# A change to a kernel

A Trainium2 kernel in raw Bass. Each change is traced through the code before it is run; then its result is given, and at the end why.

## The inputs

From the reference program:

~~~python
kernel_name = 'mk_conv_attn_hybrid_d2_conv_nchw256_r4_d4c63b'
~~~

The reference program's inputs, by name, type and shape:

~~~text
x: float32 [4, 64, 16, 16]
L0_conv_proj1_w: float32 [64, 64]
L0_conv_proj1_b: float32 [64]
L0_conv_conv0_w: float32 [64, 1, 5, 5]
L0_conv_conv0_b: float32 [64]
L0_conv_inproj_w: float32 [64, 64]
L0_conv_inproj_b: float32 [64]
L0_conv_dw_w: float32 [64, 1, 3, 3]
L0_conv_dw_b: float32 [64]
L0_conv_ln_g: float32 [64]
L0_conv_ln_b: float32 [64]
L0_conv_off_w: float32 [64, 144]
L0_conv_off_b: float32 [144]
L0_conv_mask_w: float32 [64, 72]
L0_conv_mask_b: float32 [72]
L0_conv_outproj_w: float32 [64, 64]
L0_conv_outproj_b: float32 [64]
L0_conv_conv_w: float32 [64, 64]
L0_conv_conv_b: float32 [64]
L0_conv_proj2_w: float32 [64, 64]
L0_conv_proj2_b: float32 [64]
L1_attn_att_w: float32 [192]
L1_attn_z_w: float32 [64, 128]
L1_attn_z_b: float32 [64]
L1_attn_r_w: float32 [64, 128]
L1_attn_r_b: float32 [64]
L1_attn_f_w: float32 [64, 128]
L1_attn_f_b: float32 [64]
L1_ffn_router_w: float32 [8, 64]
L1_ffn_w1: float32 [8, 64, 64]
L1_ffn_b1: float32 [8, 64]
L1_ffn_w2: float32 [8, 64, 64]
L1_ffn_b2: float32 [8, 64]
~~~

## The kernel

This version passes the check below. Parts that the changes do not touch are left out, as marked.

~~~python
import math
from contextlib import ExitStack
import concourse.bass as bass
from concourse import mybir
ALU = mybir.AluOpType
ACT = mybir.ActivationFunctionType
AX_X = mybir.AxisListType.X
F32 = mybir.dt.float32
BF16 = mybir.dt.bfloat16
I32 = mybir.dt.int32
P = 128
B, C, H, W = 4, 64, 16, 16
BL = 2
BH = B // BL
HW = H * W
N = BL * HW
IT = HW // P
G, GC, K3 = 8, 8, 3
NPT = K3 * K3
XL = 4
XQ = W // XL
XG = XL * G
VW = XL * C
OM = 3 * G * NPT
E = 8
EP = E // 2
# ... lines 27 to 33 left out
TILE = 32
TG = P // TILE
PE5, PE3 = 20, 9
AR = 3
POOLED = (3, 4)
# ... lines 39 to 45 stand in the diff
    ("proj1", P), ("w5", 25), ("w3", 9), ("b_proj1", 1), ("b_conv0", 1), ("b_dw", 1), ("g_ln", 1), ("b_ln", 1),
    ("eps", 1), ("one", 1), ("minus_one", 1), ("b_proj2", 1), ("b_outproj", 1), ("b_conv", 1), ("wb", 1), ("wc", 1),
    ("b_z", 1), ("b_r", 1), ("b_f", 1), ("b1", EP), ("later", 2), ("ident2", C),
    ("ident", P), ("wa", BH), ("center", P), ("mean", P),
# ... lines 50 to 55 left out
COL = {}
# ... lines 57 to 61 left out
CUTS = [0, COL["ident"][0], COL["inproj"][0], COL["outproj_t"][0], COL["w1"][0], NCOL]
def conv_attn_moe(nc, A_x, A_w, v_dram, out):
    ctx = ExitStack()
    with ctx:
        def sb(name, shape, dt=F32):
            return ctx.enter_context(nc.sbuf_tensor(name, shape, dt))
        def sem(name):
            return ctx.enter_context(nc.semaphore(name))
        wts = sb("wts", [P, NCOL])
        def w(name, a=0, b=None, p0=0, p1=P):
            at, width = COL[name]
            return wts[p0:p1, at + a:at + (width if b is None else b)]
        def half(bh):
            return bh * 64, bh * 64 + 64
# ... lines 76 to 78 left out
        ident4 = sb("ident4", [P, TILE])
        center4 = sb("center4", [P, 2, C])
        cenh = sb("cenh", [P, P])
        w_oc = sb("w_oc", [P, P])
# ... lines 83 to 95 stand in the diff
        h_dense = sb("h_dense", [P, BL, VWX, H, XQ])
        b_dwc = sb("b_dwc", [P, 1])
# ... lines 98 to 112 left out
        over_sum = sb("over_sum", [P, BL])
        far = sb("far", [1, BL], I32)
        ym = sb("ym", [P, BL, K3, NPT * XG])
        terms = sb("terms", [P, BL, K3, K3, NPT * XG])
# ... lines 117 to 140 left out
        def late(*shape, place="prod"):
            size = 1
            for n in shape:
                size *= n
            whole = (prod[:, :, :, :, :].rearrange("p b y x c -> p b (y x c)") if place == "prod"
                     else terms[:, :, :, :, :].rearrange("p b x y c -> p b (x y c)"))
            assert taken[place] + size <= whole.shape[2]
            flat = whole[:, :, taken[place]:taken[place] + size]
            taken[place] += size
            return flat if len(shape) == 1 else flat.rearrange("p b (a n) -> p b a n", a=shape[0])
        t0 = late(HW, place="terms")
        xh = late(HW, place="terms")
        q = late(HW, place="terms")
# ... lines 154 to 160 stand in the diff
        zt = late(HW)
        rt = late(HW)
        ft = late(HW)
        rx_ = late(HW)
        fz_ = late(HW)
        gsum = late(HW)
        sq2 = late(HW)
# ... lines 168 to 173 stand in the diff
        h_act = prod[:, :, :, :, :].rearrange("p b y x c -> p b (y x c)")[:, :, 0:EP * BH * HW].rearrange(
            "p b (e n) -> p b e n", e=EP)
        h_cmb = late(2, BH * HW)
# ... lines 177 to 184 left out
        NT = IT * BH
# ... lines 186 to 189 left out
        p1 = sb("p1", [P, BL, NT, E])
# ... lines 191 to 194 left out
        k2 = sb("k2", [P, BL, NT])
        p2 = sb("p2", [P, BL, NT, E])
        both = sb("both", [P, BL, NT, E])
        apart = sb("apart", [P, BL, NT, E])
        gap = sb("gap", [P, BL, NT])
# ... lines 200 to 209 stand in the diff
        x_loaded = sem("x_loaded")
        pads_zero = sem("pads_zero")
        zeros_set = sem("zeros_set")
        edges_cleared = sem("edges_cleared")
        ones_set = sem("ones_set")
        idle_set = sem("idle_set")
# ... lines 216 to 219 left out
        diag3_set = sem("diag3_set")
        cenh_set = sem("cenh_set")
# ... lines 222 to 227 stand in the diff
        acc5_step = sem("acc5_step")
        taps5_done = sem("taps5_done")
# ... lines 230 to 236 left out
        h_ready = sem("h_ready")
        h_copied = sem("h_copied")
# ... lines 239 to 244 stand in the diff
        sq1_done = sem("sq1_done")
        var1_done = sem("var1_done")
# ... lines 247 to 262 left out
        a5_copied = sem("a5_copied")
# ... lines 264 to 270 left out
        over_done = sem("over_done")
        over_total = sem("over_total")
        far_set = sem("far_set")
        a5_done = sem("a5_done")
        prod_done = sem("prod_done")
# ... lines 276 to 282 left out
        d2_done = sem("d2_done")
# ... lines 284 to 286 left out
        sq2_done = sem("sq2_done")
        var2_done = sem("var2_done")
        ln2_done = sem("ln2_done")
        rstd2_done = sem("rstd2_done")
        xh_done = sem("xh_done")
# ... lines 292 to 310 left out
        z_done = sem("z_done")
        f_done = sem("f_done")
# ... lines 313 to 319 stand in the diff
        ln3_done = sem("ln3_done")
        rstd3_done = sem("rstd3_done")
        x2_done = sem("x2_done")
        base_done = sem("base_done")
        route_done = sem("route_done")
        rsub_done = sem("rsub_done")
# ... lines 326 to 330 left out
        combT_copied = sem("combT_copied")
        hid_done = sem("hid_done")
        gelu_done = sem("gelu_done")
        spread_done = sem("spread_done")
        hcmb_done = sem("hcmb_done")
# ... lines 336 to 338 left out
        w_loaded = [sem(f"w_loaded{i}") for i in range(len(CUTS) - 1)]
# ... lines 340 to 360 left out
        def row_group(r):
            return r * TILE, r * TILE + TILE
# ... lines 363 to 370 left out
        def tap3_banks(bl, first, last):
            at = QB * (1 - bl)
# ... lines 373 to 379 left out
        def hid_out(bl, ep, bh):
            at = ep % 2 * HW
            return bank(bl, bh)[:, at:at + HW]
        def hid_in(bl, ep):
            at = ep % 2 * HW
            return ps[:, bl * QB:bl * QB + BH, at:at + HW]
# ... lines 386 to 392 stand in the diff
        def slab_pair(bl, half_):
            first = SLAB_BANKS[2 * half_]
            return ps[:, first:first + 2, bl * VW:(bl + 1) * VW]
# ... lines 396 to 407 left out
        def a5_rows(bl, first, last):
            i, at = (0, first) if first < AR else (1, first - AR)
# ... lines 410 to 413 left out
        def _(sp):
            sp.dma_start(x_in[:, :, :], A_x).then_inc(x_loaded, 16)
            for i in (1, 3):
                sp.dma_start(wts[:, CUTS[i]:CUTS[i + 1]], A_w[:, CUTS[i]:CUTS[i + 1]]).then_inc(w_loaded[i], 16)
            sp.wait_ge(zeros_set, 1)
            for dy in FETCHED:
                for bh in range(BH):
                    e0, e1 = edge_rows(bh, dy)
# ... lines 422 to 427 stand in the diff
                    for bh in range(BH):
                        d0, d1_ = inner_rows(bh, dy)
                        s0 = d0 + (dy - K5 // 2) * XQ
                        sp.dma_start(v_win[d0:d1_, bl, dy, :], v_tok[s0:s0 + d1_ - d0, bl, :]).then_inc(
                            (v_above if dy < K5 // 2 else v_below)[bl], 16)
            for bl in range(BL):
                for bh in range(BH):
                    p0, p1_ = half(bh)
                    inside = v_blocks[BL * bh + bl, :, 2:2 + H, :].rearrange("q y n -> y q n")
                    sp.dma_start(inside, v_tok[p0:p1_, bl, :]).then_inc(v_stored[bl], 16)
            for bl in range(BL):
                sp.wait_ge(v_stored[bl], 16 * BH)
# ... lines 440 to 444 left out
        def _(pool):
# ... lines 446 to 468 left out
            g.tensor_scalar(cenh[:, :], w("center"), 0.5, None, ALU.mult).then_inc(cenh_set, 1)
            g.tensor_scalar(xb[:, :, :], x_in[:, :, :], w("b_proj2"), None, ALU.add).then_inc(xb_ready, 1)
            pool.wait_ge(w_loaded[2], 16)
            left = w("b_row", p1=PARTS)
            for i in range(PARTS - 1):
# ... lines 474 to 477 left out
                g.tensor_scalar(b_row_rest[:, i, :], b_row_part[:, i, :], w("later", i, i + 1, 0, PARTS), None,
                                ALU.mult).then_inc(b_row_step, 1)
                pool.wait_ge(b_row_step, 3 * i + 2)
                g.tensor_tensor(b_row_rest[:, i, :], b_row_rest[:, i, :], left, ALU.add).then_inc(b_row_step, 1)
                left = b_row_rest[:, i, :]
# ... lines 483 to 490 stand in the diff
                    pool.wait_ge(b2_step, 2 * i)
                g.tensor_copy(b2_parts[:, i, :], left).then_inc(b2_step, 1)
                if i < PARTS - 1:
                    pool.wait_ge(b2_step, 2 * i + 1)
                    g.tensor_tensor(b2_rest[:, i, :], left, b2_parts[:, i, :], ALU.subtract).then_inc(b2_step, 1)
                    left = b2_rest[:, i, :]
            pool.wait_ge(ones_set, 4)
# ... lines 498 to 502 left out
            def products(bl, dy):
# ... lines 504 to 506 left out
                weights = a5_rows_sb[:, bl, dy - AR, :].rearrange("p (d x) -> p d x", d=K5)
                g.tensor_tensor(prod[:, bl, dy, :, :].rearrange("p d (x c) -> p d x c", c=GC), win,
                                weights.unsqueeze(3).broadcast_to([P, K5, XG, GC]),
                                ALU.mult).then_inc(pool_prod_done, 1)
            def near_terms(bl):
                pool.wait_ge(ym_done, K3 * (bl + 1))
                pool.wait_ge(near_x_done, bl + 1)
                g.tensor_tensor(terms[:, bl, 1, :, :], ym[:, bl, :, :],
                                near_hat[:, bl, :].unsqueeze(1).broadcast_to([P, K3, NPT * XG]),
                                ALU.mult).then_inc(near_term_done, 1)
            near_terms(0)
            near_terms(1)
            for bl in range(BL):
# ... lines 520 to 526 stand in the diff
                    pool.wait_ge(v_stored[bl], 16 * BH)
# ... lines 528 to 536 left out
                    def hats(dst, axis, coordinate):
                        at = wts[:, bass.ds(g0 + coordinate, 1)].broadcast_to([P, NPT * XG])
# ... lines 539 to 581 left out
            for bl in range(BL):
                pool.wait_ge(prinv_done, bl + 1)
                g.tensor_copy(inv_tok[:, bl, :, :, :], prinv[:, bl, :, :].unsqueeze(3).broadcast_to([P, IT, BH, C])
# ... lines 585 to 593 stand in the diff
            LN_EXP = "natural_log_exp_and_others"
            act.dma_start(wts[:, CUTS[0]:CUTS[1]], A_w[:, CUTS[0]:CUTS[1]]).then_inc(w_loaded[0], 16)
            for i in (2, 4):
                act.dma_start(wts[:, CUTS[i]:CUTS[i + 1]], A_w[:, CUTS[i]:CUTS[i + 1]]).then_inc(w_loaded[i], 16)
            a.preload_act_table(ACT.Gelu)
            act.wait_ge(w_loaded[0], 16)
            act.wait_ge(pads_zero, 1)
            for bl in range(BL):
                act.wait_ge(proj1_done, bl + 1)
                a.activation(upad[:, bl, 2:2 + H, 2:2 + W], grid(bank(bl, 0)[:, 0:HW]), ACT.Gelu,
                             bias=w("b_proj1")).then_inc(u_ready, 1)
            a.preload_act_table_set(LN_EXP)
# ... lines 606 to 619 stand in the diff
                             hpad[:, bl, 1:1 + H, 1:1 + W].rearrange("p y (q x) -> p x y q", x=XL), ACT.Copy).then_inc(h_copied, 1)
            for bl in range(BL):
                act.wait_ge(taps3_done, bl + 1)
                a.activation(by_tap3[:, bl, 0:TG // 2, :], tap3_banks(bl, 0, TG // 2), ACT.Copy).then_inc(out3_act, 1)
            def square(bl, src, dst, ready, done, bias=0.0):
                act.wait_ge(ready, bl + 1)
                a.activation(dst[:, bl, :], src, ACT.Square, bias=bias).then_inc(done, 1)
            def inverse_std(bl, log, dst, ready, between, done, src=None):
                act.wait_ge(ready, bl + 1)
                a.activation(log[:, bl, :], bank(bl, 1)[:, HW:2 * HW] if src is None else src, ACT.Ln,
                             bias=w("eps")).then_inc(between, 1)
                act.wait_ge(between, bl + 1)
                a.activation(dst[:, bl, :], log[:, bl, :], ACT.Exp, scale=-0.5).then_inc(done, 1)
# ... lines 633 to 682 left out
            def softmax_exp(bl):
                act.wait_ge(nbias_done, bl + 1)
                for bh in range(BH):
                    for it in range(IT):
                        a.activation(pr[:, bl, bh * IT + it, :], bank(bl, bh)[:, it * HW:(it + 1) * HW], ACT.Exp,
                                     bias=nbias[:, bl, it, bh:bh + 1],
                                     accum_out=prsum[:, bl, it, bh:bh + 1]).then_inc(exp_done, 1)
            def copy_turned(bl, bh):
                act.wait_ge(pT_done, BH * bl + bh + 1)
                a.activation(prT[:, bl, bh, :], bank(bl, bh), ACT.Copy).then_inc(pT_copied_act, 1)
            def copy_inverse(bl):
                act.wait_ge(inv_row_done, bl + 1)
                a.activation(inv_row[:, bl, :], bank(bl, 0)[:, 0:HW], ACT.Copy).then_inc(inv_row_copied, 1)
            def gates(bl):
                act.wait_ge(gates_done, 2 * bl + 1)
                a.activation(rt[:, bl, :], bank(bl, 3)[:, HW:2 * HW], ACT.Tanh, bias=half_rf[:, 0:1],
                             scale=0.5).then_inc(r_done, 1)
                a.activation(zt[:, bl, :], bank(bl, 3)[:, 0:HW], ACT.Tanh, bias=w("b_z")).then_inc(z_done, 1)
# ... lines 701 to 711 stand in the diff
            copy_a5(1)
            copy_slabs(0, 0)
# ... lines 714 to 723 stand in the diff
            softmax_exp(1)
# ... lines 725 to 746 left out
        def _(dve):
# ... lines 748 to 764 left out
            def add_taps(bl):
                dve.wait_ge(conv5_done, bl + 1)
                dve.wait_ge(acc5_step, (bl + 1) * (K5 * K5 - PE5))
                v.tensor_tensor(hpad[:, bl, 1:1 + H, 1:1 + W], grid(h_ps(bl)), grid(acc5[:, bl, :]),
                                ALU.add).then_inc(h_ready, 1)
# ... lines 770 to 778 left out
            for bl in range(BL):
                dve.wait_ge(taps3_done, bl + 1)
# ... lines 781 to 787 stand in the diff
            normed1(1)
            for bl in range(BL):
                dve.wait_ge(v_done, bl + 1)
                v.tensor_copy(v_tok[:, bl, :], bank(bl, 0)[:, 0:CELLS]).then_inc(v_copied, 1)
# ... lines 792 to 831 left out
            def products(bl, dy):
                if dy == K5 // 2:
                    dve.wait_ge(v_copied, bl + 1)
# ... lines 835 to 837 left out
                win = window(bl, dy)
# ... lines 839 to 847 stand in the diff
                v.tensor_tensor(samp[:, bl, :].rearrange("p (x c) -> p x c", c=GC),
                                close_ps(bl).rearrange("p (x c) -> p x c", c=GC),
                                rsum[:, bl, :].unsqueeze(2).broadcast_to([P, XG, GC]), ALU.mult).then_inc(samp_done, 1)
            def gate_u(bl):
                dve.wait_ge(attn0_done, bl + 1)
                dve.wait_ge(u_ready, bl + 1)
                dve.wait_ge(combos_copied, 1)
                v.scalar_tensor_tensor(out=grid(zu[:, bl, :]), in0=grid(bank(bl, 2)[:, 0:HW]), scalar=b_oc[:, 0:1],
                                       in1=upad[:, bl, 2:2 + H, 2:2 + W], op0=ALU.add,
                                       op1=ALU.mult).then_inc(zu_done, 1)
# ... lines 858 to 861 left out
            def normed2(bl):
                dve.wait_ge(rstd2_done, bl + 1)
                v.tensor_tensor(xh[:, bl, :], bank(bl, 1)[:, 0:HW], rstd2[:, bl, :], ALU.mult).then_inc(xh_done, 1)
                dve.wait_ge(xh_done, bl + 1)
                v.tensor_scalar(q[:, bl, :], xh[:, bl, :], w("wc"), w("wb"), ALU.mult, ALU.add).then_inc(q_done, 1)
# ... lines 867 to 891 left out
            def scale_att(bl):
                dve.wait_ge(att_done, bl + 1)
                dve.wait_ge(inv_row_copied, bl + 1)
                v.tensor_tensor(att[:, bl, :], bank(bl, 2)[:, HW:2 * HW], inv_row[:, bl, :],
                                ALU.mult).then_inc(att_scaled, 1)
            def gated(bl):
                dve.wait_ge(r_done, bl + 1)
                v.scalar_tensor_tensor(out=rx_[:, bl, :], in0=rt[:, bl, :], scalar=0.5, in1=xh[:, bl, :], op0=ALU.mult,
                                       op1=ALU.mult).then_inc(rx_done, 1)
                dve.wait_ge(rx_done, bl + 1)
                dve.wait_ge(t0h_done, bl + 1)
                v.tensor_tensor(gsum[:, bl, :], rx_[:, bl, :], t0h[:, bl, :], ALU.add).then_inc(gsum_done, 1)
                dve.wait_ge(z_done, bl + 1)
# ... lines 905 to 914 stand in the diff
            softmax(0)
# ... lines 916 to 923 left out
            for bl in range(BL):
# ... lines 925 to 932 stand in the diff
            inverse_sums(1)
# ... lines 934 to 937 left out
            gate_u(0)
# ... lines 939 to 946 stand in the diff
            copy_turned(0, 0)
# ... lines 948 to 956 left out
            def routed(build, *outside):
# ... lines 958 to 963 left out
                steps[0] += 1
# ... lines 965 to 971 stand in the diff
            rank = w("rank").unsqueeze(1).broadcast_to([P, NT, E])
            routed(lambda b: v.tensor_reduce(rmax[:, b, :], logits(b), AX_X, ALU.max), route_done)
            for bl in range(BL):
                dve.wait_ge(route_step[bl], 1)
                v.tensor_tensor(rsub[:, bl, :, :], logits(bl), over_e(rmax, bl), ALU.subtract).then_inc(rsub_done, 1)
# ... lines 977 to 1000 left out
            routed(lambda b: v.tensor_copy(cparts[:, b, :, 1, :], crest[:, b, :, :]))
            for bl in range(BL):
                dve.wait_ge(route_step[bl], steps[0])
                v.tensor_tensor(cparts[:, bl, :, 2, :], crest[:, bl, :, :], cparts[:, bl, :, 1, :],
                                ALU.subtract).then_inc(comb_done, 1)
# ... lines 1006 to 1012 stand in the diff
                dve.wait_ge(spread_done, n + 1)
                if n >= 4:
                    dve.wait_ge(y_done, n - 3)
                v.tensor_tensor(h_cmb[:, bl, ep % 2, :], h_act[:, bl, ep, :], spread_bank(n),
                                ALU.mult).then_inc(hcmb_done, 1)
            for bl in range(BL):
                dve.wait_ge(base_done, bl + 1)
                dve.wait_ge(y_done, 2 * EP - 2 + 2 * bl)
                v.tensor_tensor(res[:, bl, :], bank(bl, 3)[:, 0:HW], base_out[:, bl, :], ALU.add).then_inc(res_done, 1)
        @block.tensor
        def _(pe):
            def mm(out_, lhsT, rhs, start=True, stop=True):
                return nc.tensor.matmul(out_, lhsT, rhs, start=start, stop=stop, skip_group_check=True)
            def keep_warm(n, into):
                for _ in range(n):
                    mm(into, idle[:, 0:P], idle[:, :])
# ... lines 1029 to 1052 left out
            def conv3(bl):
                pe.wait_ge(h_ready, bl + 1)
                for first in range(0, PE3, TG):
                    for r in range(TG):
                        p0, p1_ = row_group(r)
# ... lines 1058 to 1062 left out
            def sum_taps3(bl):
# ... lines 1064 to 1066 left out
                for part in range(2):
                    for bh in range(BH):
                        o0, o1 = half(bh)
                        last = mm(d1_ps(bl)[o0:o1, :].rearrange("p (x n) -> p n x", x=XL), center4[:, part, :],
# ... lines 1071 to 1085 stand in the diff
            def values(bl):
                pe.wait_ge(h_copied, bl + 1)
                pe.wait_ge(halo_copied, 2 * bl + 2)
                for part, (e0, e1) in enumerate(((2, 2 + XL), (0, 2), (2 + XL, VWX))):
                    mm(bank(bl, 0)[:, e0 * C:e1 * C].rearrange("p (x c) -> p x c", c=C), ones[:, part, :],
                       b_row[:, 0:C].unsqueeze(1).broadcast_to([PARTS, e1 - e0, C]), part == 0, False)
                for e in range(VWX):
                    for bh in range(BH):
                        p0, p1_ = half(bh)
# ... lines 1095 to 1103 left out
            def offsets(bl):
                pe.wait_ge(x1_done, bl + 1)
                for kind in (2, 1, 0):
                    for xl in range(XL):
                        for bh in range(BH):
                            p0, p1_ = half(bh)
                            into = om_ps(bl, kind).rearrange("p (q x g) -> p q x g", x=XL, g=G)[p0:p1_, :, xl, :]
                            last = mm(into, tokens(x1, bl, bh, xl),
                                      w("offmask", kind * NPT * G, (kind + 1) * NPT * G, p0, p1_), False, True)
                    if kind == 2:
                        last.then_inc(mask_done, 1)
                last.then_inc(off_done, 1)
# ... lines 1116 to 1126 stand in the diff
            sum_taps3(1)
            pe.wait_ge(w_loaded[2], 16)
            pe.wait_ge(ones_set, 4)
            pe.wait_ge(b_row_step, 3 * PARTS - 2)
# ... lines 1131 to 1141 left out
            def window_weights(bl):
# ... lines 1143 to 1147 left out
                for jx in order:
# ... lines 1149 to 1152 left out
                    for jy in range(K3):
# ... lines 1154 to 1158 left out
                        if jy:
                            last = mm(a5_rows(bl, AR, AR + jy)[:, :, jx:jx + K3, :], unit, term[:, cut:K3],
# ... lines 1161 to 1170 stand in the diff
                    pe.wait_ge(pool_prod_done, len(POOLED) + POOLED.index(dy) + 1)
                else:
                    pe.wait_ge(prod_done, PRODUCT_ORDER.index((1, dy)) + 1)
                for dx in range(K5):
                    n = at * K5 + dx
                    o0, o1 = row_group(n % TG)
                    for r in range(TG):
                        p0, p1_ = row_group(r)
# ... lines 1179 to 1188 left out
            def sum_slabs(bl):
                pe.wait_ge(a5_copied, BL)
                pe.wait_ge(slabs_act, bl + 1)
                pe.wait_ge(slabs_dve, bl + 1)
                for r in range(TG):
                    o0, o1 = row_group(r)
                    last = mm(close_ps(bl)[o0:o1, :], ident4[:, :], by_slab[:, bl, r, :])
# ... lines 1196 to 1202 stand in the diff
                pe.wait_ge(slow_done, bl + 1)
                for xl in range(XL):
                    for bh in range(BH):
                        p0, p1_ = half(bh)
                        last = mm(turned_ps(bl)[p0:p1_, xl * 64:xl * 64 + 64], samp[p0:p1_, bl, xl * C:(xl + 1) * C],
                                  w("ident2", p0=p0, p1=p1_))
                last.then_inc(sT_done, 1)
            def project(bl):
                pe.wait_ge(sT_copied, bl + 1)
                mm(bank(bl, 2)[:, 0:HW], w_oc[:, :], samp_t[:, bl, :]).then_inc(attn0_done, 1)
# ... lines 1213 to 1218 stand in the diff
                mm(bank(bl, 1)[:, HW:2 * HW], w("mean"), tile[:, bl, :]).then_inc(done, 1)
            def scores(bl, it):
                if it == 0:
                    pe.wait_ge(q_done, bl + 1)
                    pe.wait_ge(t0_copied, bl + 1)
                for m in range(2):
                    for bh in range(BH):
                        p0, p1_ = half(bh)
                        o0, o1 = half(m)
                        c0 = it * P + m * 64
# ... lines 1229 to 1254 left out
            def attend(bl):
# ... lines 1256 to 1258 left out
                for jt in range(IT):
                    for bh in range(BH):
                        p0, p1_ = half(bh)
# ... lines 1262 to 1269 stand in the diff
                pe.wait_ge(nbias_done, bl + 1)
# ... lines 1271 to 1276 left out
            def centre3(bl):
# ... lines 1278 to 1313 stand in the diff
            turn(1, 0)
# ... lines 1315 to 1318 left out
            forget_x(1)
# ... lines 1320 to 1331 stand in the diff
                for it in range(IT):
                    at = NT * E + it * BH
                    last = mm(bank(bl, 2)[:, at:at + BH], rstd3[:, bl, it * P:(it + 1) * P], w("ident")[:, 0:P:C])
                last.then_inc(rstd_turned, 1)
            def hidden(pair, bl):
# ... lines 1337 to 1340 left out
                for ep in (2 * pair, 2 * pair + 1):
                    for bh in range(BH):
                        p0, p1_ = half(bh)
                        at = (ep * BH + bh) * P
                        last = mm(hid_out(bl, ep, bh), w("w1", at, at + P, p0, p1_), x2[p0:p1_, bl, :])
# ... lines 1346 to 1376 stand in the diff
                for bh in range(BH):
                    p0, p1_ = half(bh)
                    last = mm(bank(bl, 3)[p0:p1_, 0:HW], w("w2", ep * C, (ep + 1) * C),
                              h_cmb[:, bl, ep % 2, bh * HW:(bh + 1) * HW], False, ep == EP - 1)
# ... lines 1381 to 1389 stand in the diff
            hidden(0, 0)
            hidden(0, 1)
# ... lines 1392 to 1412 stand in the diff
    import numpy as np
# ... lines 1414 to 1468 left out
    for bh in range(BH):
# ... lines 1470 to 1474 left out
    pick = np.zeros((P, EP, 2, C), np.float32)
# ... lines 1476 to 1506 left out
~~~

## The check

Each version is built for the chip and then run in the instruction-level simulator with its race detector on. The run must end, and the outputs must be finite and agree with the reference within bounds. A version can fail by a data race, a semaphore race, a deadlock, NaN or inf, wrong values, a read of memory that it has not written, or a refusal by the build. The simulator fills memory that was never written with NaN and refuses most reads of bytes that still belong to an earlier tile.

## Change 1, to the kernel above

~~~diff
--- before.py
+++ after.py
@@ -39,7 +39,7 @@
 VECTOR_ROWS = (2, 0, 1)
 PRODUCT_ORDER = tuple((bl, dy) for bl in range(BL) for dy in VECTOR_ROWS)
 FETCHED = (3, 0, 4, 1)
-WARM = {"projection": 8, "conv5": 2, "weights": 3, "close_l0": 2, "route": 4}
+WARM = {"projection": 8, "conv5": 2,  "route": 4}
 QB = 4
 PARTS = 3
 FIELDS = [
@@ -83,13 +83,14 @@
         b_oc = sb("b_oc", [P, 1])
         w2c = sb("w2c", [P, P])
         half_rf = sb("half_rf", [P, 2])
-        pick_b = sb("pick_b", [PARTS * E, EP * P], BF16)
+        pick_b = sb("pick_b", [2 * TILE, EP * P], BF16)
         ident_b = sb("ident_b", [P, P], BF16)
         b_row = sb("b_row", [PARTS, C + OM], BF16)
         b_row_rest = sb("b_row_rest", [PARTS, 2, C + OM])
         b_row_part = sb("b_row_part", [PARTS, 2, C + OM], BF16)
         b2_parts = sb("b2_parts", [PARTS * E, PARTS, C], BF16)
         b2_rest = sb("b2_rest", [PARTS * E, 2, C])
+        b2_stack = sb("b2_stack", [PARTS * TILE, C], BF16)
         upad = sb("upad", [P, BL, UP, UP])
         acc5 = sb("acc5", [P, BL, HW])
         hpad = sb("hpad", [P, BL, HP, HP])
@@ -154,7 +155,6 @@
         t0h = late(HW, place="terms")
         base_out = late(HW, place="terms")
         xh_tok = late(IT, P, place="terms")
-        t2 = late(HW, place="terms")
         pr = late(BH * IT, HW)
         prT = late(BH, IT * HW)
         att = late(HW)
@@ -168,6 +168,7 @@
         lnv2 = late(HW)
         rstd2 = late(HW)
         sq3 = late(HW)
+        fz_half = late(HW, place="terms")
         lnv3 = late(HW, place="terms")
         rstd3 = late(HW, place="terms")
         x2 = late(HW, place="terms")
@@ -200,10 +201,11 @@
         lead = sb("lead", [P, BL, NT])
         tilt = sb("tilt", [P, BL, NT, E])
         router_c = sb("router_c", [P, BH * E])
+        router_h = sb("router_h", [P, BH * E])
         comb = sb("comb", [P, BL, NT, E])
         crest = sb("crest", [P, BL, NT, E])
-        cparts = sb("cparts", [P, BL, NT, PARTS, E], BF16)
-        comb_t = sb("comb_t", [PARTS * E, BL, BH * HW], BF16)
+        cparts = sb("cparts", [P, BL, NT, TILE // E, E], BF16)
+        comb_t = sb("comb_t", [PARTS * TILE, BL, BH * HW], BF16)
         ps = ctx.enter_context(nc.psum_tensor("ps", [P, BL * QB, 512], F32))
         def bank(bl, i):
             return ps[:, bl * QB + i, :]
@@ -222,6 +224,8 @@
         half_set = sem("half_set")
         pick_set = sem("pick_set")
         b2_step = sem("b2_step")
+        pads_cleared = sem("pads_cleared")
+        experts_copied = sem("experts_copied")
         b_row_step = sem("b_row_step")
         proj1_done = sem("proj1_done")
         u_ready = sem("u_ready")
@@ -239,6 +243,8 @@
         halo_copied = sem("halo_copied")
         combos_done = sem("combos_done")
         combos_copied = sem("combos_copied")
+        dw_bias_done = sem("dw_bias_done")
+        dw_bias_copied = sem("dw_bias_copied")
         d1_done = sem("d1_done")
         v_done = sem("v_done")
         v_copied = sem("v_copied")
@@ -313,7 +319,7 @@
         rx_done = sem("rx_done")
         fz_done = sem("fz_done")
         gsum_done = sem("gsum_done")
-        t2_done = sem("t2_done")
+        base_step = sem("base_step")
         d3_done = sem("d3_done")
         sq3_done = sem("sq3_done")
         var3_done = sem("var3_done")
@@ -386,7 +392,7 @@
         def expert(n):
             return n // 4 * 2 + n % 2, n // 2 % BL
         def spread_bank(n):
-            return bank(n % 2, 2) if n // 2 != 2 else bank(0, n % 2)
+            return bank(n % 2, 2) if n // 2 % 2 == 0 else bank(0, n % 2)
         SLAB_BANKS = (2, 3, 6, 7)
         def slab_out(r):
             return ps[:, SLAB_BANKS[r], :].rearrange("p (b n) -> p b n", b=BL)
@@ -422,6 +428,12 @@
                     sp.dma_start(v_win[e0:e1, :, dy, :], zeros[0:e1 - e0, :].rearrange("p (b n) -> p b n", b=BL)
                                  ).then_inc(edges_cleared, 16)
             sp.wait_ge(edges_cleared, len(FETCHED) * BH * 16)
+            sp.wait_ge(pick_set, 1)
+            sp.dma_start(pick_b[TILE:TILE + PARTS * E, :], pick_b[0:PARTS * E, :]).then_inc(experts_copied, 16)
+            sp.wait_ge(pads_cleared, 1)
+            sp.wait_ge(b2_step, 2 * PARTS - 1)
+            for i in range(PARTS):
+                sp.dma_start(b2_stack[i * TILE:i * TILE + PARTS * E, :], b2_parts[:, i, :]).then_inc(experts_copied, 16)
             for bl in range(BL):
                 sp.wait_ge(v_copied, bl + 1)
                 for dy in FETCHED:
@@ -483,8 +495,10 @@
             pool.wait_ge(b_row_step, 3 * PARTS - 3)
             g.tensor_copy(b_row[:, :], left).then_inc(b_row_step, 1)
             pool.wait_ge(w_loaded[4], 16)
-            g.tensor_copy(pick_b[:, :], w("pick", p1=PARTS * E)).then_inc(pick_set, 1)
+            g.tensor_copy(pick_b[0:PARTS * E, :], w("pick", p1=PARTS * E)).then_inc(pick_set, 1)
             g.tensor_copy(ident_b[:, :], w("ident")).then_inc(pick_set, 1)
+            g.memset(b2_stack[:, :], 0.0).then_inc(pads_cleared, 1)
+            g.memset(cparts[:, :, :, PARTS, :], 0.0).then_inc(pads_cleared, 1)
             left = w("b2", p1=PARTS * E)
             for i in range(PARTS):
                 if i:
@@ -520,7 +534,7 @@
                 for dy in POOLED:
                     products(bl, dy)
             for bl in range(BL):
-                pool.wait_ge(far_set, bl + 1)
+                pool.wait_ge(far_set, 1)
                 is_far = pool.value_load(far[0:1, bl:bl + 1], min_val=0, max_val=1)
                 with pool.If(is_far > 0):
                     pool.wait_ge(samp_done, bl + 1)
@@ -585,9 +599,14 @@
                               ).then_inc(inv_tok_set, 1)
             for bl in range(BL):
                 pool.wait_ge(x2_done, bl + 1)
-                pool.wait_ge(t2_done, bl + 1)
+                pool.wait_ge(gsum_done, bl + 1)
+                pool.wait_ge(fz_done, bl + 1)
                 pool.wait_ge(combT_copied, BL)
-                g.tensor_tensor(base_out[:, bl, :], t2[:, bl, :], x2[:, bl, :], ALU.add).then_inc(base_done, 1)
+                g.tensor_tensor(base_out[:, bl, :], gsum[:, bl, :], x2[:, bl, :], ALU.add).then_inc(base_step, 1)
+                g.tensor_scalar(fz_half[:, bl, :], fz_[:, bl, :], 0.5, None, ALU.mult).then_inc(base_step, 1)
+                pool.wait_ge(base_step, 2 * bl + 2)
+                g.tensor_tensor(base_out[:, bl, :], base_out[:, bl, :], fz_half[:, bl, :],
+                                ALU.add).then_inc(base_done, 1)
         @block.scalar
         def _(act):
             a = nc.scalar
@@ -606,14 +625,8 @@
             act.wait_ge(taps5_done, 1)
             for bl in range(BL):
                 a.activation(by_tap5[:, bl, 0:TG // 2, :], tap5_banks(bl, 0, TG // 2), ACT.Copy).then_inc(out5_act, 1)
-            act.wait_ge(combos_done, 1)
-            act.wait_ge(w_loaded[1], 16)
-            act.wait_ge(ones_set, 4)
-            a.activation(w_oc[:, :], bank(1, 2)[:, HW:HW + P], ACT.Copy)
-            a.activation(b_oc[:, :], bank(1, 2)[:, HW + P:HW + P + 1], ACT.Identity, bias=w("b_conv"))
-            a.activation(b_dwc[:, :], bank(1, 2)[:, HW + P + 1:HW + P + 2], ACT.Copy)
-            a.activation(router_c[:, :], bank(1, 3)[:, HW + P:HW + P + BH * E], ACT.Copy)
-            a.activation(w2c[:, :], bank(1, 3)[:, HW:HW + P], ACT.Copy).then_inc(combos_copied, 1)
+            act.wait_ge(dw_bias_done, 1)
+            a.activation(b_dwc[:, :], bank(1, 2)[:, HW:HW + 1], ACT.Copy).then_inc(dw_bias_copied, 1)
             for bl in range(BL):
                 act.wait_ge(h_ready, bl + 1)
                 a.activation(h_dense[:, bl, 2:2 + XL, :, :],
@@ -701,11 +714,20 @@
                 act.wait_ge(gates_done, 2 * bl + 2)
                 a.activation(ft[:, bl, :], bank(bl, 2)[:, 0:HW], ACT.Tanh, bias=half_rf[:, 1:2],
                              scale=0.5).then_inc(f_done, 1)
+            def copy_combos():
+                act.wait_ge(combos_done, 1)
+                a.activation(w_oc[:, :], bank(1, 0)[:, 0:P], ACT.Copy)
+                a.activation(w2c[:, :], bank(1, 0)[:, P:2 * P], ACT.Copy)
+                a.activation(b_oc[:, :], bank(1, 0)[:, 2 * P:2 * P + 1], ACT.Identity, bias=w("b_conv"))
+                routed = bank(1, 0)[:, 2 * P + 1:2 * P + 1 + BH * E]
+                a.activation(router_c[:, :], routed, ACT.Copy)
+                a.activation(router_h[:, :], routed, ACT.Copy, scale=0.5).then_inc(combos_copied, 1)
             mask_exp(0)
             near_x(0)
             near_x(1)
             abs_y(1)
             mask_exp(1)
+            copy_combos()
             over(0)
             over(1)
             copy_a5(0)
@@ -714,10 +736,10 @@
             copy_slabs(1, 0)
             samples(0)
             samples(1)
-            square(0, bank(0, 1)[:, 0:HW], sq2, d2_done, sq2_done)
-            inverse_std(0, lnv2, rstd2, var2_done, ln2_done, rstd2_done)
-            square(1, bank(1, 1)[:, 0:HW], sq2, d2_done, sq2_done)
-            inverse_std(1, lnv2, rstd2, var2_done, ln2_done, rstd2_done)
+            for bl in range(BL):
+                square(bl, bank(bl, 1)[:, 0:HW], sq2, d2_done, sq2_done)
+            for bl in range(BL):
+                inverse_std(bl, lnv2, rstd2, var2_done, ln2_done, rstd2_done)
             a.preload_act_table_set("exp_and_others")
             copy_tokens(0)
             softmax_exp(0)
@@ -781,7 +803,7 @@
                 v.tensor_copy(by_tap3[:, bl, TG // 2:TG, :], tap3_banks(bl, TG // 2, TG)).then_inc(out3_dve, 1)
             def normed1(bl):
                 dve.wait_ge(rstd1_done, bl + 1)
-                dve.wait_ge(combos_copied, 1)
+                dve.wait_ge(dw_bias_copied, 1)
                 v.scalar_tensor_tensor(out=xn[:, bl, :], in0=d1_ps(bl), scalar=b_dwc[:, 0:1], in1=rstd[:, bl, :],
                                        op0=ALU.add, op1=ALU.mult).then_inc(xn_done, 1)
             normed1(0)
@@ -839,9 +861,9 @@
                 v.tensor_tensor(prod[:, bl, dy, :, :].rearrange("p d (x c) -> p d x c", c=GC), win,
                                 a5_rows(bl, dy, dy + 1)[:, 0].unsqueeze(3).broadcast_to([P, K5, XG, GC]),
                                 ALU.mult).then_inc(prod_done, 1)
-            def flags(bl):
-                dve.wait_ge(over_total, bl + 1)
-                v.tensor_scalar(far[:, bl:bl + 1], bank(bl, 1)[0:1, 511:512], 0.0, None, ALU.is_gt).then_inc(far_set, 1)
+            def flags():
+                dve.wait_ge(over_total, 1)
+                v.tensor_scalar(far[:, :], bank(0, 0)[0:1, 512 - BL:512], 0.0, None, ALU.is_gt).then_inc(far_set, 1)
             def normalise(bl):
                 dve.wait_ge(sum_done, bl + 1)
                 dve.wait_ge(rsum_done, bl + 1)
@@ -905,10 +927,6 @@
                 dve.wait_ge(f_done, bl + 1)
                 v.scalar_tensor_tensor(out=fz_[:, bl, :], in0=ft[:, bl, :], scalar=1.0, in1=zt[:, bl, :], op0=ALU.add,
                                        op1=ALU.mult).then_inc(fz_done, 1)
-                dve.wait_ge(fz_done, bl + 1)
-                dve.wait_ge(gsum_done, bl + 1)
-                v.scalar_tensor_tensor(out=t2[:, bl, :], in0=fz_[:, bl, :], scalar=0.5, in1=gsum[:, bl, :],
-                                       op0=ALU.mult, op1=ALU.add).then_inc(t2_done, 1)
             def normed3(bl):
                 dve.wait_ge(rstd3_done, bl + 1)
                 v.tensor_tensor(x2[:, bl, :], bank(bl, 0)[:, 0:HW], rstd3[:, bl, :], ALU.mult).then_inc(x2_done, 1)
@@ -925,8 +943,7 @@
                 for dy in VECTOR_ROWS:
                     products(bl, dy)
                     if bl and dy == VECTOR_ROWS[0]:
-                        flags(0)
-                        flags(1)
+                        flags()
             mask_sums(0)
             mask_sums(1)
             inverse_sums(0)
@@ -939,8 +956,8 @@
             gate_u(1)
             copy_t0(0)
             normed2(0)
+            normed2(1)
             copy_t0(1)
-            normed2(1)
             score_max(0)
             t0_xh(0)
             score_max(1)
@@ -965,7 +982,7 @@
             def over_e(t, bl):
                 return t[:, bl, :].unsqueeze(2).broadcast_to([P, NT, E])
             def logits(bl):
-                return bank(bl, 2)[:, 0:NT * E].rearrange("p (t e) -> p t e", e=E)
+                return bank(bl, 3)[:, 0:NT * E].rearrange("p (t e) -> p t e", e=E)
             def rstd_tok(bl):
                 return bank(bl, 2)[:, NT * E:NT * E + NT]
             steps = [0]
@@ -1006,7 +1023,7 @@
             for bl in range(BL):
                 dve.wait_ge(combT_done, bl + 1)
                 v.tensor_copy(comb_t[:, bl, :],
-                              bank(bl, 2).bitcast(BF16)[0:PARTS * E, 0:BH * HW]).then_inc(combT_copied, 1)
+                              bank(bl, 2).bitcast(BF16)[0:PARTS * TILE, 0:BH * HW]).then_inc(combT_copied, 1)
             for n in range(EP * BL):
                 ep, bl = expert(n)
                 dve.wait_ge(gelu_done, n + 1)
@@ -1071,15 +1088,17 @@
                                   by_tap3[:, bl, 2 * bh + part, :].rearrange("p (n x) -> p n x", x=XL),
                                   part == 0, part == 1)
                 last.then_inc(d1_done, 1)
+            def dw_bias():
+                pe.wait_ge(w_loaded[1], 16)
+                mm(bank(1, 2)[:, HW:HW + 1], w("center"), w("b_dw")).then_inc(dw_bias_done, 1)
             def combos():
-                pe.wait_ge(w_loaded[1], 16)
                 pe.wait_ge(w_loaded[3], 16)
-                mm(bank(1, 2)[:, HW:HW + P], w("outproj_t"), w("conv"))
-                mm(bank(1, 2)[:, HW + P:HW + P + 1], w("conv"), w("b_outproj"))
-                mm(bank(1, 2)[:, HW + P + 1:HW + P + 2], w("center"), w("b_dw"))
                 pe.wait_ge(w_loaded[4], 16)
-                mm(bank(1, 3)[:, HW + P:HW + P + BH * E], w("center"), w("router"))
-                mm(bank(1, 3)[:, HW:HW + P], w("proj2_t"), w("center")).then_inc(combos_done, 1)
+                pe.wait_ge(v_copied, BL)
+                mm(bank(1, 0)[:, 0:P], w("outproj_t"), w("conv"))
+                mm(bank(1, 0)[:, P:2 * P], w("proj2_t"), w("center"))
+                mm(bank(1, 0)[:, 2 * P:2 * P + 1], w("conv"), w("b_outproj"))
+                mm(bank(1, 0)[:, 2 * P + 1:2 * P + 1 + BH * E], w("center"), w("router")).then_inc(combos_done, 1)
             def variance1(bl):
                 pe.wait_ge(sq1_done, bl + 1)
                 mm(var1_ps(bl), w("mean"), sq[:, bl, :]).then_inc(var1_done, 1)
@@ -1116,11 +1135,11 @@
             pe.wait_ge(diag5_set, 1)
             pe.wait_ge(u_ready, 2)
             conv5()
-            combos()
+            dw_bias()
             sum_taps5(0)
             sum_taps5(1)
             pe.wait_ge(diag3_set, 1)
-            pe.wait_ge(combos_copied, 1)
+            pe.wait_ge(dw_bias_copied, 1)
             conv3(0)
             conv3(1)
             sum_taps3(0)
@@ -1161,10 +1180,10 @@
                                       jx == order[0] and jy == 1,
                                       jx == order[-1] and jy == K3 - 1)
                 last.then_inc(a5_done, 1)
-            def flags(bl):
-                pe.wait_ge(over_done, bl + 1)
-                pe.wait_ge(a5_copied, BL)
-                mm(bank(bl, 1)[0:1, 511:512], over_sum[:, bl:bl + 1], w("one")).then_inc(over_total, 1)
+            def flags():
+                pe.wait_ge(over_done, BL)
+                pe.wait_ge(prod_done, len(VECTOR_ROWS))
+                mm(bank(0, 0)[0:1, 512 - BL:512], w("one"), over_sum[:, :]).then_inc(over_total, 1)
             def slab_tiles(at):
                 dy = ROWS[at]
                 if dy in POOLED:
@@ -1196,7 +1215,7 @@
                 last.then_inc(sum_done, 1)
             def shortcut(bl):
                 pe.wait_ge(xb_ready, 1)
-                pe.wait_ge(far_set, BL)
+                pe.wait_ge(a5_copied, bl + 1)
                 mm(bank(bl, 1)[:, 0:HW], w("center"), xb[:, bl, :], True, False)
             def to_channels(bl):
                 pe.wait_ge(samp_done, bl + 1)
@@ -1213,6 +1232,7 @@
             def close_l0(bl):
                 pe.wait_ge(zu_done, bl + 1)
                 mm(bank(bl, 1)[:, 0:HW], w2c[:, :], zu[:, bl, :], False, True).then_inc(d2_done, 1)
+            def outer(bl):
                 mm(bank(bl, 2)[:, 0:HW], w("proj2"), zu[:, bl, :]).then_inc(t0_done, 1)
             def variance(bl, tile, ready, done):
                 pe.wait_ge(ready, bl + 1)
@@ -1262,8 +1282,10 @@
                         last = mm(bank(bl, 2)[p0:p1_, HW:2 * HW], xh_tok[:, bl, jt, p0:p1_],
                                   prT[:, bl, bh, jt * HW:(jt + 1) * HW], False, jt == IT - 1)
                 last.then_inc(att_done, 1)
-            def gates_x(bl):
+            def reset_x(bl):
+                pe.wait_ge(xh_done, bl + 1)
                 mm(bank(bl, 3)[:, HW:2 * HW], w("rx"), xh[:, bl, :], True, False)
+            def update_x(bl):
                 mm(bank(bl, 3)[:, 0:HW], w("zx"), xh[:, bl, :], False, False)
             def forget_x(bl):
                 pe.wait_ge(xtok_copied, bl + 1)
@@ -1278,36 +1300,40 @@
                 pe.wait_ge(cenh_set, 1)
                 pe.wait_ge(gsum_done, bl + 1)
                 mm(bank(bl, 0)[:, 0:HW], w("center"), gsum[:, bl, :], True, False)
+                route(bl, gsum, router_c, True)
                 pe.wait_ge(fz_done, bl + 1)
                 mm(bank(bl, 0)[:, 0:HW], cenh[:, :], fz_[:, bl, :], False, True).then_inc(d3_done, 1)
-            pe.wait_ge(v_copied, BL)
-            keep_warm(WARM["weights"], bank(1, 0))
+                route(bl, fz_, router_h, False).then_inc(route_done, 1)
+            combos()
             window_weights(0)
+            pe.wait_ge(combos_copied, 1)
             window_weights(1)
-            flags(0)
-            flags(1)
+            shortcut(0)
+            flags()
+            shortcut(1)
             window_sum()
-            shortcut(0)
             sum_slabs(0)
             sum_slabs(1)
             to_channels(0)
-            shortcut(1)
+            to_channels(1)
             project(0)
-            to_channels(1)
+            project(1)
             close_l0(0)
-            project(1)
+            close_l0(1)
             variance(0, sq2, sq2_done, var2_done)
-            keep_warm(WARM["close_l0"], bank(0, 0))
-            close_l0(1)
+            outer(0)
             variance(1, sq2, sq2_done, var2_done)
+            outer(1)
+            reset_x(0)
             scores(0, 0)
             scores(0, 1)
             token_major(0)
+            update_x(0)
             scores(1, 0)
             scores(1, 1)
             token_major(1)
-            for bl in range(BL):
-                gates_x(bl)
+            reset_x(1)
+            update_x(1)
             turn(0, 0)
             forget_x(0)
             turn(0, 1)
@@ -1320,12 +1346,12 @@
             attend(1)
             for bl in range(BL):
                 gates(bl)
-            def route(bl):
-                pe.wait_ge(t2_done, bl + 1)
+            def route(bl, part, weights, first):
+                pe.wait_ge(z_done, bl + 1)
                 for it in range(IT):
-                    last = mm(bank(bl, 2)[:, it * BH * E:(it + 1) * BH * E], t2[:, bl, it * P:(it + 1) * P],
-                              router_c[:, :])
-                last.then_inc(route_done, 1)
+                    last = mm(bank(bl, 3)[:, it * BH * E:(it + 1) * BH * E], part[:, bl, it * P:(it + 1) * P],
+                              weights[:, :], first and it == 0, not first)
+                return last
             def turn_rstd(bl):
                 pe.wait_ge(rstd3_done, bl + 1)
                 pe.wait_ge(rsub_done, bl + 1)
@@ -1346,31 +1372,36 @@
                 last.then_inc(hid_done, 1)
             def turn_comb(bl):
                 pe.wait_ge(pick_set, 2)
+                pe.wait_ge(pads_cleared, 2)
                 pe.wait_ge(comb_done, bl + 1)
                 turned = bank(bl, 2).bitcast(BF16)
                 for bh in range(BH):
                     for it in range(IT):
                         c0 = bh * HW + it * P
-                        last = nc.tensor.transpose(
-                            turned[0:PARTS * E, c0:c0 + P],
-                            cparts[:, bl, it * BH + bh, :, :].rearrange("p a e -> p (a e)"), ident_b[:, :])
+                        for r in range(PARTS):
+                            o0, o1 = row_group(r)
+                            last = nc.tensor.transpose(
+                                turned[o0:o1, c0:c0 + P],
+                                cparts[:, bl, it * BH + bh, :, :].rearrange("p a e -> p (a e)"), ident_b[:, :])
                 last.then_inc(combT_done, 1)
             def bias2(bl):
-                pe.wait_ge(b2_step, 2 * PARTS - 1)
-                for i in range(PARTS):
-                    for bh in range(BH):
-                        p0, p1_ = half(bh)
-                        mm(bank(bl, 3)[p0:p1_, 0:HW], b2_parts[:, i, :], comb_t[:, bl, bh * HW:(bh + 1) * HW],
-                           i == 0, False)
-            def spread(n):
-                ep, bl = expert(n)
-                if n < 2:
-                    pe.wait_ge(combT_copied, n + 1)
-                elif n // 2 == 2:
+                pe.wait_ge(experts_copied, 16 * (PARTS + 1))
+                pe.wait_ge(combT_copied, bl + 1)
+                for bh in range(BH):
+                    p0, p1_ = half(bh)
+                    mm(bank(bl, 3)[p0:p1_, 0:HW], b2_stack[:, :], comb_t[:, bl, bh * HW:(bh + 1) * HW], True, False)
+            def spread_pair(first):
+                if first == 2:
                     pe.wait_ge(gelu_done, 6)
-                else:
-                    pe.wait_ge(hcmb_done, (n - 1, n - 3)[n // 6])
-                mm(spread_bank(n), pick_b[:, ep * P:(ep + 1) * P], comb_t[:, bl, :]).then_inc(spread_done, 1)
+                elif first > 2:
+                    pe.wait_ge(hcmb_done, first - 2)
+                for n in (first, first + 1):
+                    if first == 0:
+                        pe.wait_ge(combT_copied, n + 1)
+                    ep, bl = expert(n)
+                    at = n % 2 * TILE
+                    mm(spread_bank(n), pick_b[at:at + PARTS * E, ep * P:(ep + 1) * P],
+                       comb_t[at:at + PARTS * E, bl, :]).then_inc(spread_done, 1)
             def second(n):
                 ep, bl = expert(n)
                 pe.wait_ge(hcmb_done, n + 1)
@@ -1381,9 +1412,9 @@
                 last.then_inc(y_done, 1)
             for bl in range(BL):
                 centre3(bl)
-                route(bl)
             for bl in range(BL):
                 variance(bl, sq3, sq3_done, var3_done)
+            pe.wait_ge(rsub_done, 1)
             keep_warm(WARM["route"], bank(0, 3))
             for bl in range(BL):
                 turn_rstd(bl)
@@ -1392,21 +1423,17 @@
             for bl in range(BL):
                 turn_comb(bl)
             hidden(1, 0)
-            spread(0)
-            spread(1)
+            spread_pair(0)
+            for bl in range(BL):
+                bias2(bl)
             hidden(1, 1)
-            for bl in range(BL):
-                bias2(bl)
-            spread(2)
+            spread_pair(2)
             second(0)
-            spread(3)
             second(1)
-            spread(4)
-            spread(5)
+            spread_pair(4)
             second(2)
             second(3)
-            spread(6)
-            spread(7)
+            spread_pair(6)
             for n in range(4, 2 * EP):
                 second(n)
 def _packed(i):
~~~

### Trace

1. The hunks, in order.
- `WARM` loses `"weights"` and `"close_l0"`.
- `pick_b` grows to 64 partitions; `b2_stack` [96, C] is new.
- `t2` is dropped and `fz_half` added, both in `terms`.
- `router_h` is new; `cparts` gets 4 parts; `comb_t` gets 96 partitions.
- Semaphores `pads_cleared`, `experts_copied`, `dw_bias_done` and `dw_bias_copied` are new; `base_step` replaces `t2_done`.
- `spread_bank` alternates by pair.
- SP gains four SBUF-to-SBUF DMAs. Pool gains two memsets, a `far_set` wait of 1, and a three-op `base_out`.
- ACT splits the combos copy and reorders squares and inverses.
- DVE changes: the `normed1` wait, one `flags()`, `t2` removed, `normed2(1)` earlier, `logits` in bank 3, and a 96-partition `comb_t` copy.
- PE changes: `dw_bias`, `combos` in bank(1,0), `flags`, `shortcut`, `outer`, `reset_x`/`update_x`, `route`, `turn_comb`, `bias2`, `spread_pair`, and the issue order.

2. `WARM`: both removed keys lose their `keep_warm` calls in the same diff. The remaining uses in the diff name `"route"`, which is kept.

3. `fz_half` in `terms`: `t2` had HW elements there, and `fz_half` takes the same HW before `lnv3`. The later offsets are unchanged.

4. `dw_bias`: it writes one column, `bank(1, 2)[:, HW:HW + 1]`, after `w_loaded[1]`. ACT waits `dw_bias_done`, copies to `b_dwc` and increments `dw_bias_copied`. `normed1` and the PE before `conv3` both wait for that. ACT loses `act.wait_ge(ones_set, 4)` and `act.wait_ge(w_loaded[1], 16)`. The moved copies read PSUM and `w("b_conv")`, which sits before `ident` and so under `w_loaded[0]`. What `ones_set` counts is left out, so nothing is concluded from it.

5. `combos` in bank(1,0): PE waits `v_copied` BL, so the value cells there are read. Columns are 0:128, 128:256, 256 and 257:273, each written once with start=True. The Trainium skill's page on PSUM says `first_mm` clears bits, not data, so earlier columns keep their values. `window_weights(1)` is the next writer and stands behind `pe.wait_ge(combos_copied, 1)`. ACT reaches `copy_combos()` after `mask_exp(1)`, whose inputs come from offsets issued earlier on PE. No cycle shows.

6. `flags`: lhsT `w("one")` [128,1] and rhs `over_sum` [128,2] give [1,2] at columns 510:512 of bank(0,0). The rows there occupy 3·5·32 = 480 columns, so there is no overlap. PE waits `prod_done` 3, the last DVE read of bl 0's rows. DVE runs `flags()` after product 4, while `window_sum` needs products up to 6, which follow it in DVE order. `sum_slabs` comes later still, so the flag is read before that phase. `far_set` now counts to 1, and Pool waits for 1. Closed.

7. `shortcut(bl)`: does another reader hold bank(bl,1)? DVE rows 0..2 are in bank 0, rows 3 and 4 go through `copy_a5`, and `a5_copied` bl+1 covers ACT. The old flag columns in bank(bl,1) are gone, so dropping `far_set` is harmless. `close_l0` adds later without start; the slab banks are 2, 3, 6 and 7.

8. LayerNorm 2 order: PE issues close_l0(0), close_l0(1), variance(0), outer(0), variance(1), outer(1). ACT does both squares, then both inverses. DVE does copy_t0(0), normed2(0), normed2(1), copy_t0(1). The first trip needs `zu_done` 1, then 2, both from gates earlier on DVE; `d2_done` 2 feeds square(1), `var2_done` 2 feeds normed2(1), and `outer(1)` feeds copy_t0(1). Each wait points backward.

9. `reset_x(0)` before scores and `token_major(0)`: could the latter clear bank(0,3)'s bits before `update_x(0)`? The old `gates_x` wrote all 512 columns of bank 3 right after `token_major` without waiting for `xtok_copied`, while `forget_x` waits for it. The token-major output is therefore not in bank 3. Scores use banks (bl,0) and (bl,1), as `softmax_exp` reads show. Closed.

10. `route`: in bank(bl,3), the first call starts at it=0 (columns 0:16). At it=1 (columns 16:32) the bits are clear, so it overwrites. The `fz_` call has start=False and adds. The sum is gsum·R + fz·R/2, the old t2·R. `z_done` and `gsum_done` cover the readers of z and r. `keep_warm` into bank(0,3) follows `rsub_done` 1. `bias2` restarts bank(bl,3) after `combT_copied`. `base_out` = gsum + x2 + fz/2, with `base_step` 2, then 4.

11. `turn_comb`: [128, 32] turned into partitions 0:32, 32:64 and 64:96. Part 3 is zeroed under `pads_cleared` 2. `b2_stack` is zeroed (`pads_cleared` 1), then receives rows 0:24, 32:56 and 64:88 after `b2_step` 5. The product over 96 rows equals the three old products.

12. `spread_pair` banks: n=0,1 use (0,2),(1,2); 2,3 use (0,0),(0,1); 4,5 the first pair again; 6,7 the second again. Waits are `combT_copied` 1 and 2; `gelu_done` 6; `hcmb_done` 2; `hcmb_done` 4. Each frees the banks reused. The two row tiles of a pair write different banks.

13. `spread_pair` operands: for n=1, `at = 32`, so PE reads `pick_b[32:56, 128:256]`. Who wrote those bytes? Pool now writes only `pick_b[0:PARTS * E, :]`. Rows 32:56 come from `sp.dma_start(pick_b[TILE:TILE + PARTS * E, :], ...).then_inc(experts_copied, 16)`. Which PE wait covers that DMA before n=1?

14. PE's order at the tail is turn_comb(0), turn_comb(1), hidden(1,0), `spread_pair(0)`, then `bias2(0)`. The only wait on the new semaphore is in `bias2`: `pe.wait_ge(experts_copied, 16 * (PARTS + 1))`, i.e. 64. It stands after `spread_pair(0)`. Inside `spread_pair(0)` only `combT_copied` is waited. `pick_set` 2 in `turn_comb` orders Pool's writes, which are the DMA's source, not its destination.

15. Could another chain carry the DMA's completion? SP does not wait for `experts_copied`; it goes on to `v_copied` and issues more DMAs, whose semaphores reach other engines. The Trainium skill's DMA page states that completion is not FIFO per issuing engine and that only the full count on a DMA's own semaphore shows its data landed. A later `v_stored` therefore says nothing about this DMA. n=1's read has no edge from the write. In time the DMA is likely to land long before, so the values may be right, yet the order is missing.

16. Ranking: the unordered pair, SP's DMA write of `pick_b[32:56]` against PE's read in `spread_pair(0)` at n=1, exists on every schedule. From n=3 on the reads are covered by the wait in `bias2`. No deadlock or arithmetic fault was found elsewhere. The forecast is a data race report; the residual doubt is whether the detector credits queue order among SP's DMAs.

Verdict before the run: it fails with a data race (chance of passing: 14 in 100).

### Result

The version passed the check.

## Why change 1 passed

A near version failed with a data race:

~~~text
PsumBankConflict: PSUM bank conflict (core 0): PE WRITE(ps) and the earlier DVE READ(ps) both use PSUM bank 3, partitions 0-31, and nothing orders them: the earlier instruction is DVE instruction #88 and engine PE is only synchronized with DVE instructions through #85.
Prior Instruction I-788 : DVE TensorTensor wait:S[route_step0]>=1 out=[dt.float32@rsub_set:[[64, 128], [1, 32]]] in=[dt.float32@ps_set+1536:[[4096, 128], [1, 32]], dt.float32@rmax_set:[[8, 128], [1, 4], [0, 8]]] op=AluOpType.subtract  update:S[rsub_done]++1
[cut]
~~~

From that version to this one:

~~~diff
--- before.py
+++ after.py
@@ -1415,4 +1415,5 @@
             for bl in range(BL):
                 variance(bl, sq3, sq3_done, var3_done)
+            pe.wait_ge(rsub_done, 1)
             keep_warm(WARM["route"], bank(0, 3))
             for bl in range(BL):
~~~

The most fragile place is the warm-up before `turn_rstd`. `keep_warm(WARM["route"], bank(0, 3))` writes PSUM bank 3. The change moves `logits` from `bank(bl, 2)` to `bank(bl, 3)`, so for `bl` 0 the DVE subtract into `rsub` reads that same bank. Before the change the logits lay in bank 2, which kept these matmuls off them. Now `pe.wait_ge(rsub_done, 1)` does. The first `rsub_done` increment comes from the `bl` 0 subtract, so one is enough for `bank(0, 3)`, and the maximum it subtracts is taken earlier on DVE.

The near version lacks only that line. Its message pairs a PE write with DVE #88, the subtract that reads `ps_set+1536` (3 × 512, bank 3), while PE is synchronized only through #85. The rule is in the message and in the Trainium skill's PSUM page: two engines on one bank and quadrant must be ordered.

The `pick_b[32:56]` read at `n` = 1 has no printed wait on `experts_copied` before it. It likely gets its order from SP's later `v_win` DMAs, which product readers on Pool must await and PE awaits through `pool_prod_done`. The waits on `v_above` and `v_below` are not printed.

On a chip. No chip run of this version is shown, and a pass in the simulator leaves that open.

The trace in hindsight. Steps 15 and 16 went wrong. Step 15 said a later DMA's semaphore "says nothing about this DMA", and step 16 made the race certain "on every schedule". The page's warning concerns a later DMA that uses fewer engines. The same page says each semaphore increment is a strongly ordered write, landing after every earlier write of that SDMA engine, across its queues.

The recount was skipped. The 24-partition copy into `pick_b` uses 12 engines. A later `v_win` copy, if it has 60 or 56 partitions as `s0 = d0 + (dy - K5 // 2) * XQ` suggests, uses 15 or 14. HWDGE takes the lowest-numbered engines, so its full count covers the first 12. Only `v_stored` was tried as a carrier; the `v_above`/`v_below` increments and PE's `pool_prod_done` wait, both printed, were not followed. The checker's treatment of queue order is likely, not shown.

Step 10 named the true risk correctly, but gave it half a sentence and did not check that a count of 1 means `bl` 0.

To carry over. When a change moves an operand to another PSUM bank, look for warm-up matmuls that write that bank and match the wait's count to the last reader. Before calling a DMA unordered, follow later DMAs of the same queue to awaited semaphores and compare the engines each uses.
